# A change to a kernel

A Trainium2 kernel in Tile for eight cores. Each change is traced through the code before it is run; then its result is given, and at the end why.

## The kernel

This version passes the check below. Parts that the changes do not touch are left out, as marked.

~~~python
from concourse import bass, mybir
from concourse.masks import make_identity
F32 = mybir.dt.float32
BF = mybir.dt.bfloat16
AF = mybir.ActivationFunctionType
OP = mybir.AluOpType
AX = mybir.AxisListType
G8 = [list(range(8))]
EPS = 1e-5
C0 = 40.0
C1 = 46.0
I32 = mybir.dt.int32
XTH = 127.0
BIG = 30000.0
# ... lines 15 to 17 left out
class K:
    def __init__(self, tc, ins, outs):
        self.tc, self.nc, self.ins, self.out = tc, tc.nc, ins, outs[0]
    def sb(self, shape, dt, name, bufs=None, tag=None):
        return self.pool.tile(shape, dt, name=name, tag=tag or name, bufs=bufs or 1)
    def ps(self, tag, shape, dt=F32):
        return self.pp.tile(shape, dt, name=tag, tag=tag, bufs={"s": 3, "acc": 2, "m": 3}[tag])
    def loads(self):
        nc, ins = self.nc, self.ins
        nc.scalar.preload_act_table_set("natural_log_exp_and_others")
        x = ins["L0_attn_x"]
        self.xo = self.sb([128, 2, 128], BF, "xo")
        nc.sync.dma_start(out=self.xo[:], in_=x[0, :, :].rearrange("(t p) c -> p t c", p=128))
        self.Wa = Wa = ins["L0_attn_W_attn"][:, :].rearrange("(s t p) c -> p s t c", p=128, s=3)
# ... lines 32 to 35 left out
        self.col = {}
        r = 0
        for nm, n in (("L0_attn_b_attn", 24), ("L1_attn_bd", 1), ("L1_attn_D", 1), ("L1_attn_ln2_g", 1), ("L1_attn_ln2_b", 1), ("L1_attn_b1", 4)):
# ... lines 39 to 44 stand in the diff
            nc.gpsimd.tensor_copy(out=self.wa[0:1, k, 2, 0:1], in_=self.xnoT[0:1, 0:1])
# ... lines 46 to 57 stand in the diff
        self.wbg = self.sb([40, 128], BF, "wbg")
        nc.sync.dma_start(out=self.wbg[0:32, :], in_=ins["L1_attn_Wbc"][:, :])
        nc.sync.dma_start(out=self.wbg[32:40, :], in_=ins["L1_ffn_gate_W"][:, :])
        self.bbc = self.sb([32, 1], BF, "bbc")
        nc.sync.dma_start(out=self.bbc[:], in_=ins["L1_attn_bbc"][:].unsqueeze(1))
        self.gb = self.sb([128, 2, 128], BF, "gb")
        nc.sync.dma_start(out=self.gb[:, 0, :], in_=ins["L1_attn_ln1_g"][:].unsqueeze(0).to_broadcast([128, 128]))
# ... lines 65 to 74 stand in the diff
        self.mw3 = self.sb([128, 9, 512], BF, "mw3")
        self.mw2 = self.sb([128, 9, 4, 128], BF, "mw2")
        gate = self.cr[0:1, 0, 0:1]
        for t in (self.mw1[0:1, 0, 0:1], self.mw1[0:1, 4, 0:1], self.mw1[0:1, 8, 0:1], self.mw3[0:1, 0, 0:1], self.mw3[0:1, 4, 0:1], self.mw3[0:1, 8, 0:1],
                  self.mw2[0:1, 0, 0, 0:1], self.mw2[0:1, 4, 0, 0:1], self.mw2[0:1, 8, 0, 0:1]):
            nc.gpsimd.tensor_copy(out=t, in_=gate)
        for dst, e, s in ((self.mw1, "L1_ffn_w1_e", "L1_ffn_w1_s"), (self.mw3, "L1_ffn_w3_e", "L1_ffn_w3_s")):
            nc.sync.dma_start(out=dst[:, 8, :].rearrange("d (n f) -> d n f", n=8), in_=ins[s][:, :, :].rearrange("n d f -> d n f"))
            for h in range(2):
                nc.sync.dma_start(out=dst[:, 4 * h:4 * h + 4, :], in_=ins[e][4 * h:4 * h + 4].rearrange("e d f -> d e f"))
        nc.sync.dma_start(out=self.mw2[:, 8, :, :], in_=ins["L1_ffn_w2_s"][:, :, :].rearrange("n f d -> (n f) d").rearrange("(p k) d -> p k d", k=4))
        for h in range(2):
            nc.sync.dma_start(out=self.mw2[:, 4 * h:4 * h + 4, :, :], in_=ins["L1_ffn_w2_e"][4 * h:4 * h + 4].rearrange("e (p k) d -> p e k d", k=4))
    def consts(self):
        nc = self.nc
        self.idb = self.sb([128, 128], BF, "idb")
# ... lines 91 to 93 left out
        self.one = self.sb([128, 512], BF, "one")
# ... lines 95 to 99 left out
        self.Lo = self.sb([128, 128], BF, "Lo")
        nc.gpsimd.affine_select(out=self.Lo[:], in_=self.one[:, 0:128], pattern=[[-1, 128]], compare_op=OP.is_gt, fill=0.0, base=0, channel_multiplier=1)
        self.S = self.sb([128, 2, 4, 128], BF, "S")
        nc.vector.memset(self.S[:, 0, 1, :], 0.0)
        self.e127 = self.sb([128, 1], BF, "e127")
# ... lines 105 to 108 left out
        t0 = self.sb([128, 16], F32, "t0")
# ... lines 110 to 117 left out
        self.nz = self.lt[:, 0:1]
# ... lines 119 to 130 left out
        self.c0c = self.sb([128, 2], F32, "c0c")
# ... lines 132 to 148 left out
    def part1(self):
        nc, tc = self.nc, self.tc
        mvo, rso = self.layernorm(self.xo, 2, "o")
        self.xno = self.sb([128, 2, 132], BF, "xno")
# ... lines 153 to 155 left out
        self.xnoT = self.sb([128, 256], BF, "xnoT")
        pt = self.ps("m", [128, 256], BF)
        for k in range(2):
            nc.tensor.transpose(pt[:, k * 128:k * 128 + 128], self.xno[:, k, 0:128], self.idb[:])
        nc.vector.tensor_copy(out=self.xnoT[:], in_=pt[:])
        self.xnT = self.sb([128, 8, 256], BF, "xnT")
        self.xn = self.sb([128, 8, 2, 132], BF, "xn")
        self.loads_w()
        with tc.collective(replica_groups=G8, shared_outs=[self.xnT[:]], sems=1) as cc:
# ... lines 165 to 183 stand in the diff
        nc.tensor.matmul(ph[:, 0:128], lhsT=wk0, rhs=wq0, start=True, stop=True)
        nc.tensor.matmul(ph[:, 128:129], lhsT=wq0, rhs=bk0, start=True, stop=True)
        nc.tensor.matmul(ph[:, 129:130], lhsT=wk0, rhs=bq0, start=True, stop=True)
        nc.tensor.matmul(ph[:, 130:131], lhsT=bk0.to_broadcast([64, 128]), rhs=bq0, start=True, stop=True)
        H0 = self.sb([128, 128], BF, "H0")
        vv = self.sb([128, 3], F32, "vv")
        vb = self.sb([128, 2], BF, "vb")
# ... lines 191 to 196 stand in the diff
            xs = self.xnoT[:, a * 128:a * 128 + 128]
            nc.tensor.matmul(pw[:, 256 + a:257 + a], lhsT=xs, rhs=vb[:, 1:2], start=True, stop=True)
# ... lines 199 to 204 left out
        nc.vector.tensor_scalar_mul(out=nab[:], in0=ab[:, 0:2], scalar1=-1.0)
# ... lines 206 to 231 stand in the diff
                for h in range(2):
                    b = 2 * g + h
                    src = pS[:, h * 256:h * 256 + 256]
                    if h == 0:
                        jk = self.sb([128, 256], BF, "jk0", bufs=2)
                        nc.scalar.activation(out=jk[:], in_=src, func=AF.Relu, bias=ab[:, a:a + 1], accum_out=bsum[:, a, b:b + 1])
# ... lines 238 to 272 stand in the diff
            for h in range(2):
                nc.tensor.matmul(pq[:, h, :], lhsT=self.GT[:, 2 * t + h, :], rhs=self.xnoT[:], start=True, stop=True)
            for h in range(2):
                o = self.qp[:, :, 2 * t + h, :]
                i_ = pq[:, h, :].rearrange("p (q i) -> p q i", q=2)
                if h == 0:
                    nc.vector.tensor_scalar_add(out=o, in0=i_, scalar1=self.gh[:, 2 * t + h:2 * t + h + 1])
                else:
                    nc.scalar.activation(out=o, in_=i_, func=AF.Identity, bias=self.gh[:, 2 * t + h:2 * t + h + 1])
    def prep_pool(self):
        nc = self.nc
        self.wv = wv = self.sb([128, 8, 128], BF, "wv")
        nc.gpsimd.tensor_sub(out=wv[:, :, 0:127], in0=self.wa[:, 2, :, 0:127], in1=self.wa[:, 2, :, 127:128].to_broadcast([128, 8, 127]))
        nc.gpsimd.tensor_copy(out=wv[:, :, 127], in_=self.colb[:, 16:24])
        dn = self.sb([128, 128], BF, "dn")
        nc.gpsimd.tensor_scalar_mul(out=dn[:], in0=self.idb[:], scalar1=self.cols[:, self.col["L1_attn_D"]:][:, 0:1])
        cd = self.col["L1_attn_bd"]
        self.fl = []
        self.wf = wf = self.sb([128, 4, 128], BF, "wf")
# ... lines 292 to 325 stand in the diff
        nc.tensor.transpose(pt[:, 1, 32:72], self.wbg[:], self.idb[0:40, 0:40])
        self.wfT = self.sb([128, 4, 128], BF, "wfT")
# ... lines 328 to 356 stand in the diff
        nc.gpsimd.tensor_mul(out=t[0:n], in0=w, in1=self.gb[0:n, 0, :])
        nc.gpsimd.tensor_sub(out=out[:, 0:127], in0=t[0:n, 0:127], in1=t[0:n, 127:128].to_broadcast([n, 127]))
    def fold2(self, out, w, bias, n):
        nc = self.nc
        c = self.sb([128, 1], F32, "fc", bufs=2)
        j = self.sb([128, 128], F32, "fj", bufs=2)
        nc.vector.scalar_tensor_tensor(out=j[0:n], in0=w, scalar=1.0, in1=self.gb[0:n, 1, :], op0=OP.mult, op1=OP.mult, accum_out=c[0:n])
        if bias is None:
# ... lines 365 to 367 left out
    def etile(self, u, q, ks, bias, tag):
        nc = self.nc
        pf = self.ps(tag, [128, 128])
        if q == 1 and ks != 1:
            nc.tensor.matmul(pf[:], lhsT=self.S[:, 0, ks, :], rhs=self.one[:, 0:128], start=True, stop=False)
            nc.tensor.matmul(pf[:], lhsT=self.S[:, 1, ks, :], rhs=self.U[:], start=False, stop=True)
        else:
            nc.tensor.matmul(pf[:], lhsT=self.S[:, q, ks, :], rhs=self.U[:], start=True, stop=True)
# ... lines 376 to 409 stand in the diff
        nc.scalar.activation(out=bd[:, 1, :], in_=bd[:, 0, :], func=AF.Exp, bias=self.epsc[:, 4:5])
        nc.vector.tensor_single_scalar(out=bd[:, 1, :], in_=bd[:, 1, :], scalar=2.8e-10, op=OP.max)
        nc.vector.tensor_tensor(out=bd[:, 1, :], in0=pn[:, 1, :], in1=bd[:, 1, :], op=OP.is_ge)
# ... lines 413 to 441 stand in the diff
        T = lambda shape, dt, name: self.sb(shape, dt, name, tag=tags.get(name))
# ... lines 443 to 446 left out
        nc.vector.tensor_scalar(out=ip[:, 0:1], in0=ip[:, 0:1], scalar1=256.0, scalar2=self.p0[:], op0=OP.mult, op1=OP.add)
# ... lines 448 to 456 left out
        S = T([128, 2, 2048], BF, "Sx")
        xT = self.xnT[:].rearrange("p a b -> p (a b)")
        for q in range(2):
            for c in range(4):
                cs = slice(512 * c, 512 * c + 512)
# ... lines 462 to 470 left out
        pb = T([128, 2048], BF, "pbx")
# ... lines 472 to 474 left out
        yT = T([128, 128], BF, "yTx")
        dg = T([128, 2, 128], BF, "dgx")
        for q in range(2):
            ipq = ip[:, q:q + 1]
            nc.vector.tensor_scalar(out=N[:], in0=jpos[:], scalar1=ipq, scalar2=-1e30, op0=OP.is_gt, op1=OP.mult)
            for c in range(4):
                cs = slice(512 * c, 512 * c + 512)
# ... lines 482 to 501 left out
            px = self.ps("m", [128, 128])
# ... lines 503 to 505 left out
            for h in range(16):
                for c in range(4):
                    cs = slice(512 * c, 512 * c + 512)
# ... lines 509 to 515 left out
                py = self.ps("acc", [128, 128])
                for g in range(4):
                    pt = self.ps("s", [128, 4, 128], BF)
# ... lines 519 to 521 left out
                for b in range(16):
                    nc.tensor.matmul(py[:], lhsT=pT[:, b, :], rhs=self.xn[:, b // 2, b % 2, 0:128], start=b == 0, stop=b == 15)
                nc.vector.tensor_scalar_mul(out=yb[:], in0=py[:], scalar1=sc[:, 3:4])
                nc.vector.memset(yb[:, 127:128], 1.0)
                pt = self.ps("s", [128, 128], BF)
                nc.tensor.transpose(pt[:], yb[:], self.idb[:])
                nc.vector.tensor_copy(out=yT[:], in_=pt[:])
                nc.tensor.matmul(px[:], lhsT=yT[:], rhs=self.M[:, h, :], start=False, stop=h == 15)
# ... lines 530 to 537 stand in the diff
        crf = crm[:].rearrange("p c a -> p (c a)")
# ... lines 539 to 542 left out
        nc.vector.tensor_tensor_scan(out=alc[:, 1:16], data0=self.one[:, 0:15], data1=al[:, 0:15], initial=0.0, op0=OP.mult, op1=OP.add)
        pp_ = self.ps("acc", [128, 17])
        nc.tensor.matmul(pp_[:, 0:16], lhsT=self.U[:], rhs=al[:], start=True, stop=False)
        nc.tensor.matmul(pp_[:, 0:16], lhsT=self.one[:, 0:128], rhs=alc[:], start=False, stop=True)
        self.po = po = self.sb([128, 16], F32, "po")
# ... lines 548 to 625 stand in the diff
            self.zb = self.sb([128, 2, 128], BF, "zb")
# ... lines 627 to 629 left out
        st = self.sb([128, 6], F32, "nst", bufs=2)
        mv = self.sb([128, 2], F32, "nmv", bufs=2)
        rs = self.sb([128, 2], F32, "nrs", bufs=2)
        nc.vector.bn_stats(out=st[:], in_=self.x1[:, q, :])
# ... lines 634 to 648 left out
    def ssm(self):
# ... lines 650 to 655 left out
        pb = self.ps("s", [32, 256])
        nc.tensor.matmul(pb[:], lhsT=self.wfT[:, 1, 0:32], rhs=zbT[:], start=True, stop=True)
        px = self.ps("s", [128, 256])
# ... lines 659 to 683 left out
        self.py = self.ps("acc", [128, 256])
# ... lines 685 to 703 left out
    def send_state(self):
        nc, tc = self.nc, self.tc
        self.sr = self.sb([128, 8, 2, 16], F32, "sr")
        with tc.collective(replica_groups=G8, shared_outs=[self.sr[:]], sems=1) as cc:
            (r,) = cc.sems
            inc = cc.remote_dma_broadcast_einops(self.sr[:], self.stt[:, 0:2, :], remote_sem=r, repeat="R p a n -> S p R a n")
            cc.wait_inc(r, inc, acquire=[self.sr[:]])
# ... lines 711 to 776 left out
    def logits(self):
        nc = self.nc
        self.lg, self.nm, self.mk = [], [], []
        for q in range(2):
            pl = self.ps("m", [128, 8])
# ... lines 782 to 793 left out
    def gates(self):
# ... lines 795 to 809 left out
        gT = self.sb([8, 256], BF, "gT")
# ... lines 811 to 815 left out
        self.pf = self.ps("acc", [128, 2, 128])
# ... lines 817 to 844 left out
    def final(self):
        nc, tc = self.nc, self.tc
        every = self.sb([128, 8, 2, 128], BF, "every")
        with tc.collective(replica_groups=G8, shared_outs=[every[:]], sems=1) as cc:
            (r,) = cc.sems
            inc = cc.remote_dma_broadcast_einops(every[:], self.fin[:], remote_sem=r, repeat="R p t c -> S p R t c")
            cc.wait_inc(r, inc, acquire=[every[:]])
        nc.sync.dma_start(out=self.out[0, :, :].rearrange("(r p) c -> p r c", p=128), in_=every[:].rearrange("p r t c -> p (r t) c"))
    def dump(self, name, ap):
        d = self.nc.dram_tensor("dbg_" + name, list(ap.shape), ap.dtype)
        self.nc.sync.dma_start(out=d[tuple(slice(None) for _ in ap.shape)], in_=ap)
DEBUG = False
def kernel(tc, ins, outs):
    k = K(tc, ins, outs)
    with tc.sbuf_pool(name="sb", bufs=1) as pool, tc.psum_pool(name="ps", bufs=1) as pp:
# ... lines 860 to 877 stand in the diff
        k.l1_norm(1)
        with tc.manual_schedule(engines={mybir.EngineType.Activation, mybir.EngineType.DVE}):
# ... lines 880 to 907 left out
~~~

## The check

Each version is built for the chip and then run in the instruction-level simulator with its race detector on. The run must end, and the outputs must be finite and agree with the reference within bounds. A version can fail by a data race, a semaphore race, a deadlock, NaN or inf, wrong values, a read of memory that it has not written, or a refusal by the build. The simulator fills memory that was never written with NaN and refuses most reads of bytes that still belong to an earlier tile. Tile gives a tile its slot at its first write; tiles of one tag take their slots in the order in which the code first writes them, while other ready work may be reordered; a deadlock over slots is found when the kernel is built.

## Change 1, to the kernel above

~~~diff
--- before.py
+++ after.py
@@ -39,6 +39,15 @@
             nc.sync.dma_start(out=self.rows[r:r + n, :], in_=ins[nm][:].rearrange("(t p) -> t p", p=128))
             self.col[nm] = r
             r += n
+        self.loads_a()
+    def loads_a(self):
+        nc, ins = self.nc, self.ins
+        self.wp = self.sb([128, 1024], BF, "wp")
+        nc.sync.dma_start(out=self.wp[:], in_=ins["L0_attn_W_proj"][:, :])
+        self.w1n = self.sb([128, 4, 128], BF, "w1n")
+        nc.sync.dma_start(out=self.w1n[:], in_=ins["L1_attn_W1"][:, :].rearrange("(k p) c -> p k c", p=128))
+        self.w2n = self.sb([128, 512], BF, "w2n")
+        nc.sync.dma_start(out=self.w2n[:], in_=ins["L1_attn_W2"][:, :])
     def loads_w(self):
         nc, ins, Wa = self.nc, self.ins, self.Wa
         for k in range(3):
@@ -46,12 +55,6 @@
         nc.sync.dma_start(out=self.wa[:, 0, 1:, :], in_=Wa[:, 0, 1:, :])
         nc.sync.dma_start(out=self.wa[:, 1, 1:, :], in_=Wa[:, 1, 1:, :])
         nc.sync.dma_start(out=self.wa[:, 2, :, :], in_=Wa[:, 2, :, :])
-        self.wp = self.sb([128, 1024], BF, "wp")
-        nc.sync.dma_start(out=self.wp[:], in_=ins["L0_attn_W_proj"][:, :])
-        self.row1 = self.sb([1, 3, 128], BF, "row1")
-        nc.sync.dma_start(out=self.row1[:, 0, :], in_=ins["L0_attn_b_proj"][:].unsqueeze(0))
-        for q in range(2):
-            nc.sync.dma_start(out=self.row1[:, 1 + q, :], in_=ins["L1_attn_b2"][:].unsqueeze(0))
         self.wm = self.sb([128, 2, 128], BF, "wm")
         nc.sync.dma_start(out=self.wm[:, 0, :], in_=ins["L0_ffn_weight"][:, :])
         nc.sync.dma_start(out=self.wm[:, 1, :], in_=ins["L1_attn_Wd"][:, :])
@@ -65,10 +68,10 @@
         nc.sync.dma_start(out=self.gb[:, 1, :], in_=ins["L1_attn_ln1_b"][:].unsqueeze(0).to_broadcast([128, 128]))
         self.alog = self.sb([128, 16], BF, "alog")
         nc.sync.dma_start(out=self.alog[:], in_=ins["L1_attn_A_log"][:, :])
-        self.w1n = self.sb([128, 4, 128], BF, "w1n")
-        nc.sync.dma_start(out=self.w1n[:], in_=ins["L1_attn_W1"][:, :].rearrange("(k p) c -> p k c", p=128))
-        self.w2n = self.sb([128, 512], BF, "w2n")
-        nc.sync.dma_start(out=self.w2n[:], in_=ins["L1_attn_W2"][:, :])
+        self.row1 = self.sb([1, 3, 128], BF, "row1")
+        nc.sync.dma_start(out=self.row1[:, 0, :], in_=ins["L0_attn_b_proj"][:].unsqueeze(0))
+        for q in range(2):
+            nc.sync.dma_start(out=self.row1[:, 1 + q, :], in_=ins["L1_attn_b2"][:].unsqueeze(0))
     def loads_moe(self):
         nc, ins = self.nc, self.ins
         self.mw1 = self.sb([128, 9, 512], BF, "mw1")
@@ -165,19 +168,12 @@
             (ra,) = cc.sems
             ia = cc.remote_dma_broadcast_einops(self.xnT[:], self.xnoT[:], remote_sem=ra, repeat="R p f -> S p R f")
             cc.wait_inc(ra, ia, acquire=[self.xnT[:]])
-        with tc.collective(replica_groups=G8, shared_outs=[self.xn[:]], sems=1) as cc:
-            (rb,) = cc.sems
-            ib = cc.remote_dma_broadcast_einops(self.xn[:], self.xno[:], remote_sem=rb, repeat="R p t c -> S p R t c")
-            cc.wait_inc(rb, ib, acquire=[self.xn[:]])
         pc = self.ps("m", [128, 40], BF)
         nc.tensor.transpose(pc[:], self.rows[:], self.idb[0:40, 0:40])
         self.cols = self.sb([128, 40], F32, "cols")
         nc.vector.tensor_copy(out=self.cols[:], in_=pc[:])
         self.colb = self.sb([128, 40], BF, "colb")
         nc.vector.tensor_copy(out=self.colb[:], in_=pc[:])
-        self.vo = self.sb([128, 2, 128], BF, "vo")
-        nc.gpsimd.tensor_copy(out=self.vo[:, :, 0:127], in_=self.xno[:, :, 0:127])
-        nc.gpsimd.memset(self.vo[:, :, 127:128], 1.0)
         wq0, wk0 = self.wa[0:64, 0, 0, :], self.wa[0:64, 1, 0, :]
         bq0, bk0 = self.colb[0:64, 0:1], self.colb[0:64, 8:9]
         ph = self.ps("m", [128, 132])
@@ -191,6 +187,7 @@
         nc.vector.tensor_scalar_mul(out=H0[:], in0=ph[:, 0:128], scalar1=0.125)
         nc.vector.tensor_scalar_mul(out=vv[:], in0=ph[:, 128:131], scalar1=0.125)
         nc.vector.tensor_copy(out=vb[:], in_=vv[:, 0:2])
+        h2 = self.heads_a([0])
         pw = self.ps("m", [128, 264])
         nc.tensor.matmul(pw[:, 0:256], lhsT=H0[:], rhs=self.xnoT[:], start=True, stop=True)
         for a in range(2):
@@ -206,26 +203,21 @@
         self.alpha = ab[:, 2:4]
         ab256 = self.sb([128, 2], F32, "ab256")
         nc.vector.tensor_scalar_mul(out=ab256[:], in0=ab[:, 0:2], scalar1=256.0)
-        self.heads_qp([0])
-        psS = self.ps("m", [128, 2, 256])
-        for q in range(2):
-            nc.tensor.matmul(psS[:, q, :], lhsT=self.qp[:, q, 0, :], rhs=self.xnoT[:], start=True, stop=True)
-        for q in range(2):
-            o = self.S[:, q, 0:q + 1, :]
-            nc.scalar.activation(out=o.rearrange("p a j -> p (a j)"), in_=psS[:, q, 0:128 * (q + 1)], func=AF.Relu, bias=self.alpha[:, q:q + 1])
-        for q in range(2):
-            nc.vector.tensor_mul(out=self.S[:, q, q, :], in0=self.S[:, q, q, :], in1=self.Lo[:])
-        nc.vector.tensor_scalar_mul(out=self.S[:, :, 0, 0:1], in0=self.S[:, :, 0, 0:1], scalar1=self.nz)
-        pcs = self.ps("m", [128, 2])
-        for a in range(2):
-            for q in range(2):
-                nc.tensor.matmul(pcs[:, a:a + 1], lhsT=self.S[:, q, a, :], rhs=self.one[:, 0:1], start=q == 0, stop=q == 1)
-        cs = self.sb([128, 2], F32, "cs")
-        nc.vector.tensor_copy(out=cs[:], in_=pcs[:])
-        send = self.sb([128, 8, 2], F32, "send")
-        nc.vector.memset(send[:], 0.0)
+        self.heads_b([0], *h2)
+        self.prep_wp()
         bsum = self.sb([128, 2, 8], F32, "bsum")
         for g in range(4):
+            if g == 1:
+                psS = self.ps("m", [128, 2, 256])
+                for q in range(2):
+                    nc.tensor.matmul(psS[:, q, :], lhsT=self.qp[:, q, 0, :], rhs=self.xnoT[:], start=True, stop=True)
+            if g == 2:
+                for q in range(2):
+                    o = self.S[:, q, 0:q + 1, :]
+                    nc.scalar.activation(out=o.rearrange("p a j -> p (a j)"), in_=psS[:, q, 0:128 * (q + 1)], func=AF.Relu, bias=self.alpha[:, q:q + 1])
+                for q in range(2):
+                    nc.vector.tensor_mul(out=self.S[:, q, q, :], in0=self.S[:, q, q, :], in1=self.Lo[:])
+                nc.vector.tensor_scalar_mul(out=self.S[:, :, 0, 0:1], in0=self.S[:, :, 0, 0:1], scalar1=self.nz)
             for a in range(2):
                 pS = self.ps("s", [128, 512])
                 nc.tensor.matmul(pS[:], lhsT=wT[:, a * 128:a * 128 + 128], rhs=self.xnT[:, 2 * g:2 * g + 2, :].rearrange("p a c -> p (a c)"), start=True, stop=True)
@@ -238,35 +230,53 @@
                     else:
                         jk = self.sb([128, 256], BF, "jk1", bufs=2)
                         nc.vector.tensor_scalar(out=jk[:], in0=src, scalar1=nab[:, a:a + 1], scalar2=0.0, op0=OP.max, op1=OP.add, accum_out=bsum[:, a, b:b + 1])
+        pcs = self.ps("m", [128, 2])
+        for a in range(2):
+            for q in range(2):
+                nc.tensor.matmul(pcs[:, a:a + 1], lhsT=self.S[:, q, a, :], rhs=self.one[:, 0:1], start=q == 0, stop=q == 1)
+        cs = self.sb([128, 2], F32, "cs")
+        nc.vector.tensor_copy(out=cs[:], in_=pcs[:])
+        send = self.sb([128, 8, 2], F32, "send")
+        nc.vector.memset(send[:], 0.0)
         for a in range(2):
             nc.vector.tensor_scalar_add(out=bsum[:, a, 1:8:2], in0=bsum[:, a, 1:8:2], scalar1=ab256[:, a:a + 1])
             nc.vector.tensor_mul(out=bsum[:, a, :], in0=bsum[:, a, :], in1=self.gt[:])
             nc.vector.tensor_tensor_scan(out=send[:, 1:8, a], data0=self.one[:, 0:7], data1=bsum[:, a, 0:7], initial=cs[:, a:a + 1], op0=OP.mult, op1=OP.add)
         nc.vector.tensor_scalar_mul(out=send[:, :, 0], in0=send[:, :, 0], scalar1=self.kmask[:])
-        self.prep_pool()
+        with tc.collective(replica_groups=G8, shared_outs=[self.xn[:]], sems=1) as cc:
+            (rb,) = cc.sems
+            ib = cc.remote_dma_broadcast_einops(self.xn[:], self.xno[:], remote_sem=rb, repeat="R p t c -> S p R t c")
+            cc.wait_inc(rb, ib, acquire=[self.xn[:]])
         self.cr = self.sb([128, 8, 2], F32, "cr")
         with tc.collective(replica_groups=G8, shared_outs=[self.cr[:]], sems=1) as cc:
             (r,) = cc.sems
             inc = cc.remote_dma_broadcast_einops(self.cr[:], send[:], remote_sem=r, rearrange="R p S f -> S p R f")
             cc.wait_inc(r, inc, acquire=[self.cr[:]])
-    def heads_qp(self, pairs):
+    def heads_a(self, pairs):
         nc = self.nc
         if not hasattr(self, "qp"):
             self.qp = self.sb([128, 2, 16, 128], BF, "qp", tag="s8c")
             self.GT = self.sb([128, 16, 128], BF, "GT")
             self.gh = self.sb([128, 16], F32, "gh")
-        n = len(pairs)
-        t0 = pairs[0]
         pg = [self.ps("s", [128, 512]) for _ in range(2)]
         pv = [self.ps("m", [128, 8]) for _ in range(2)]
         for k, t in enumerate(pairs):
             for h in range(2):
                 s = slice(64 * h, 64 * h + 64)
                 nc.tensor.matmul(pg[h][:, k * 128:k * 128 + 128], lhsT=self.wa[s, 0, t, :], rhs=self.wa[s, 1, t, :], start=True, stop=True)
+        for k, t in enumerate(pairs):
+            for h in range(2):
+                s = slice(64 * h, 64 * h + 64)
                 nc.tensor.matmul(pv[h][:, k:k + 1], lhsT=self.wa[s, 1, t, :], rhs=self.colb[s, t:t + 1], start=True, stop=True)
+        return pg, pv
+    def heads_b(self, pairs, pg, pv):
+        nc = self.nc
+        n, t0 = len(pairs), pairs[0]
         for h in range(2):
             hs = slice(2 * t0 + h, 2 * (t0 + n), 2)
             (nc.scalar.mul if h else nc.vector.tensor_scalar_mul)(self.GT[:, hs, :], pg[h][:, 0:n * 128].rearrange("p (t c) -> p t c", c=128), 0.125)
+        for h in range(2):
+            hs = slice(2 * t0 + h, 2 * (t0 + n), 2)
             nc.vector.tensor_scalar_mul(out=self.gh[:, hs], in0=pv[h][:, 0:n], scalar1=0.125)
         for t in pairs:
             pq = self.ps("m", [128, 2, 256])
@@ -292,34 +302,63 @@
         for k, (w, n, bias) in enumerate(((self.wm[:, 1, :], 128, self.cols[:, cd:cd + 1]), (self.wbg[0:32, :], 32, self.bbc[:]), (self.idb[:], 128, None), (dn[:], 128, None))):
             self.fold(wf[0:n, k, :], w, n)
             self.fl.append((wf[0:n, k, :], w, n, bias))
-    def prep_proj(self):
-        nc = self.nc
-        wv = self.wv
-        wpT = self.sb([128, 8, 128], BF, "wpT")
+    def prep_wp(self):
+        nc = self.nc
+        self.wpT = self.sb([128, 8, 128], BF, "wpT")
         for g in range(2):
             pt = self.ps("m", [128, 4, 128], BF)
             for k in range(4):
                 nc.tensor.transpose(pt[:, k, :], self.wp[:, (4 * g + k) * 128:(4 * g + k + 1) * 128], self.idb[:])
-            nc.vector.tensor_copy(out=wpT[:, 4 * g:4 * g + 4, :], in_=pt[:])
+            nc.vector.tensor_copy(out=self.wpT[:, 4 * g:4 * g + 4, :], in_=pt[:])
+    def prep_w(self):
+        nc = self.nc
+        pt = self.ps("m", [128, 128], BF)
+        nc.tensor.transpose(pt[:], self.wm[:, 0, :], self.idb[:])
+        self.sgT = self.sb([128, 128], BF, "sgT")
+        nc.scalar.sign(out=self.sgT[:], in_=pt[:])
+        g2 = self.cols[:, self.col["L1_attn_ln2_g"]:][:, 0:1]
+        b2c = self.colb[:, self.col["L1_attn_ln2_b"]:][:, 0:1]
+        pt = self.ps("m", [128, 4, 128], BF)
+        for k in range(4):
+            nc.tensor.transpose(pt[:, k, :], self.w1n[:, k, :], self.idb[:])
+        w1T = self.sb([128, 4, 128], BF, "w1T")
+        nc.scalar.copy(out=w1T[:], in_=pt[:])
+        self.w1g = self.sb([128, 4, 128], BF, "w1g")
+        nc.vector.tensor_scalar_mul(out=self.w1g[:], in0=pt[:], scalar1=g2)
+        pt = self.ps("m", [128, 4, 128], BF)
+        for k in range(4):
+            nc.tensor.transpose(pt[:, k, :], self.w2n[:, k * 128:k * 128 + 128], self.idb[:])
+        self.w2T = self.sb([128, 4, 128], BF, "w2T")
+        nc.scalar.copy(out=self.w2T[:], in_=pt[:])
+        pb = self.ps("m", [128, 4])
+        for k in range(4):
+            nc.tensor.matmul(pb[:, k:k + 1], lhsT=w1T[:, k, :], rhs=b2c, start=True, stop=True)
+        self.b1c = self.sb([128, 4], F32, "b1c")
+        c1 = self.col["L1_attn_b1"]
+        nc.vector.tensor_add(out=self.b1c[:], in0=pb[:], in1=self.cols[:, c1:c1 + 4])
+    def prep_proj(self):
+        nc = self.nc
+        wv = self.wv
         self.M = self.sb([128, 16, 128], BF, "M")
         for g in range(2):
-            pm = [self.ps("s", [128, 512]) for _ in range(2)]
+            pm = [self.ps("m", [128, 512]) for _ in range(2)]
             for k in range(4):
                 t = 4 * g + k
                 for h in range(2):
                     s = slice(64 * h, 64 * h + 64)
-                    nc.tensor.matmul(pm[h][:, k * 128:k * 128 + 128], lhsT=wv[s, t, :], rhs=wpT[s, t, :], start=True, stop=True)
+                    nc.tensor.matmul(pm[h][:, k * 128:k * 128 + 128], lhsT=wv[s, t, :], rhs=self.wpT[s, t, :], start=True, stop=True)
             for h in range(2):
                 nc.vector.tensor_copy(out=self.M[:, 8 * g + h:8 * g + 8:2, :], in_=pm[h][:].rearrange("p (t o) -> p t o", o=128))
     def prep_l1(self):
         nc = self.nc
-        pt = self.ps("m", [128, 128], BF)
-        nc.tensor.transpose(pt[:], self.wm[:, 0, :], self.idb[:])
-        self.sgT = self.sb([128, 128], BF, "sgT")
-        nc.scalar.sign(out=self.sgT[:], in_=pt[:])
+        self.A = self.sb([128, 16], F32, "A")
+        nc.scalar.activation(out=self.A[:], in_=self.alog[:], func=AF.Exp)
+        nc.vector.tensor_scalar_mul(out=self.A[:], in0=self.A[:], scalar1=-1.0)
         wf = self.wf
         for out, w, n, bias in self.fl:
             self.fold2(out, w, bias, n)
+    def prep_l1b(self):
+        nc, wf = self.nc, self.wf
         pt = self.ps("m", [128, 4, 128], BF)
         for k, n in ((0, 128), (1, 32), (2, 128), (3, 128)):
             nc.tensor.transpose(pt[:, k, 0:n], wf[0:n, k, :], self.idb[0:n, 0:n])
@@ -328,29 +367,6 @@
         nc.vector.tensor_copy(out=self.wfT[:, 0, :], in_=pt[:, 0, :])
         nc.vector.tensor_copy(out=self.wfT[:, 1, 0:72], in_=pt[:, 1, 0:72])
         nc.vector.tensor_copy(out=self.wfT[:, 2:4, :], in_=pt[:, 2:4, :])
-        self.A = self.sb([128, 16], F32, "A")
-        nc.scalar.activation(out=self.A[:], in_=self.alog[:], func=AF.Exp)
-        nc.vector.tensor_scalar_mul(out=self.A[:], in0=self.A[:], scalar1=-1.0)
-        g2 = self.cols[:, self.col["L1_attn_ln2_g"]:][:, 0:1]
-        b2c = self.colb[:, self.col["L1_attn_ln2_b"]:][:, 0:1]
-        pt = self.ps("m", [128, 4, 128], BF)
-        for k in range(4):
-            nc.tensor.transpose(pt[:, k, :], self.w1n[:, k, :], self.idb[:])
-        w1T = self.sb([128, 4, 128], BF, "w1T")
-        nc.vector.tensor_copy(out=w1T[:], in_=pt[:])
-        self.w1g = self.sb([128, 4, 128], BF, "w1g")
-        nc.vector.tensor_scalar_mul(out=self.w1g[:], in0=pt[:], scalar1=g2)
-        pb = self.ps("m", [128, 4])
-        for k in range(4):
-            nc.tensor.matmul(pb[:, k:k + 1], lhsT=w1T[:, k, :], rhs=b2c, start=True, stop=True)
-        self.b1c = self.sb([128, 4], F32, "b1c")
-        c1 = self.col["L1_attn_b1"]
-        nc.vector.tensor_add(out=self.b1c[:], in0=pb[:], in1=self.cols[:, c1:c1 + 4])
-        pt = self.ps("m", [128, 4, 128], BF)
-        for k in range(4):
-            nc.tensor.transpose(pt[:, k, :], self.w2n[:, k * 128:k * 128 + 128], self.idb[:])
-        self.w2T = self.sb([128, 4, 128], BF, "w2T")
-        nc.vector.tensor_copy(out=self.w2T[:], in_=pt[:])
     def fold(self, out, w, n):
         nc = self.nc
         t = self.sb([128, 128], F32, "ft", bufs=2)
@@ -376,34 +392,36 @@
         nc.scalar.activation(out=self.E[:, u, :], in_=pf[:], func=AF.Exp, bias=bias, scale=-1.0)
         if q == ks:
             nc.vector.tensor_mul(out=self.E[:, u, :], in0=self.E[:, u, :], in1=self.Ui[:])
-    def unit(self, u, q, keysT):
-        nc = self.nc
-        for g in range(4):
-            hs = slice(4 * g, 4 * g + 4)
-            psc = self.ps("s", [128, 512])
-            nc.tensor.matmul(psc[:], lhsT=keysT, rhs=self.qp[:, q, hs, :].rearrange("p h i -> p (h i)"), start=True, stop=True)
-            pr = self.sb([128, 4, 128], BF, "pr", bufs=4)
-            nc.scalar.activation(out=pr[:].rearrange("p h i -> p (h i)"), in_=psc[:], func=AF.Exp, bias=self.c0c[:, 1:2])
-            nc.vector.tensor_mul(out=self.P[:, u, hs, :], in0=pr[:], in1=self.E[:, u, :].unsqueeze(1).to_broadcast([128, 4, 128]))
-    def part2(self):
-        own = ((0, 0, 0), (1, 1, 0), (2, 1, 1))
-        for u, q, ks in own:
-            self.etile(u, q, ks, self.c0c[:, 0:1], "m")
-        for u, q, ks in own:
-            self.unit(u, q, self.xnoT[:, ks * 128:ks * 128 + 128])
+    def chunk(self, u, q, keysT, g):
+        nc = self.nc
+        hs = slice(4 * g, 4 * g + 4)
+        psc = self.ps("s", [128, 512])
+        nc.tensor.matmul(psc[:], lhsT=keysT, rhs=self.qp[:, q, hs, :].rearrange("p h i -> p (h i)"), start=True, stop=True)
+        pr = self.sb([128, 4, 128], BF, "pr", bufs=5)
+        nc.scalar.activation(out=pr[:].rearrange("p h i -> p (h i)"), in_=psc[:], func=AF.Exp, bias=self.c0c[:, 1:2])
+        self.pend.append(lambda: nc.vector.tensor_mul(out=self.P[:, u, hs, :], in0=pr[:], in1=self.E[:, u, :].unsqueeze(1).to_broadcast([128, 4, 128])))
+        self.flush(3)
+    def flush(self, keep=0):
+        while len(self.pend) > keep:
+            self.pend.pop(0)()
+    def squares(self, half):
+        if half == 0:
+            self.sq = self.sb([128, 2, 16, 128], BF, "sq", tag="h")
+        for q in range(2):
+            for g in range(2 * half, 2 * half + 2):
+                v = self.qp[:, q, 4 * g:4 * g + 4, :]
+                self.nc.gpsimd.tensor_mul(out=self.sq[:, q, 4 * g:4 * g + 4, :], in0=v, in1=v)
     def check_scores(self):
         nc = self.nc
-        sq = self.sb([128, 2, 16, 128], BF, "sq", tag="s8a")
-        for q in range(2):
-            for g in range(2):
-                v = self.qp[:, q, 8 * g:8 * g + 8, :]
-                nc.gpsimd.tensor_mul(out=sq[:, q, 8 * g:8 * g + 8, :], in0=v, in1=v)
-        pn = self.ps("m", [128, 2, 32])
+        sq = self.sq
+        pn = self.pn = self.small[:, 32:96].rearrange("p (a b) -> p a b", a=2)
         for q in range(2):
             for h in range(16):
                 nc.tensor.matmul(pn[:, 0, q * 16 + h:q * 16 + h + 1], lhsT=sq[:, q, h, :], rhs=self.one[:, 0:1], start=True, stop=True)
                 for u in ((0,), (1, 2))[q]:
                     nc.tensor.matmul(pn[:, 1, q * 16 + h:q * 16 + h + 1], lhsT=self.P[:, u, h, :], rhs=self.one[:, 0:1], start=u < 2, stop=u != 1)
+    def check_scores2(self):
+        nc, pn = self.nc, self.pn
         bd = self.sb([128, 2, 32], F32, "bd_")
         nc.scalar.activation(out=bd[:, 0, :], in_=pn[:, 0, :], func=AF.Ln, bias=self.epsc[:, 3:4], scale=128.5)
         nc.scalar.activation(out=bd[:, 0, :], in_=bd[:, 0, :], func=AF.Exp, scale=0.5)
@@ -413,29 +431,36 @@
         self.cok = self.sb([128, 4], F32, "cok")
         jk = self.sb([128, 32], F32, "cjk")
         nc.vector.scalar_tensor_tensor(out=jk[:], in0=bd[:, 0, :], scalar=86.0, in1=bd[:, 1, :], op0=OP.is_le, op1=OP.mult, accum_out=self.cok[:, 0:1])
-    def check_keys(self):
-        nc, tc = self.nc, self.tc
-        nz = self.sb([128, 7, 128], BF, "nz7")
+    def live_keys(self):
+        nc = self.nc
+        self.nzk = nz = self.sb([128, 7, 128], BF, "nz7")
         nc.vector.tensor_single_scalar(out=nz[:], in_=self.E[:], scalar=0.0, op=OP.is_gt)
-        pn = self.ps("m", [128, 2])
+    def count_keys(self):
+        nc, nz = self.nc, self.nzk
+        pn = self.kn = self.small[:, 96:98]
         for q in range(2):
             L = [u for u, uq in enumerate([0, 1, 1] + [x[1] for x in self.gu]) if uq == q]
             for n, u in enumerate(L):
                 nc.tensor.matmul(pn[:, q:q + 1], lhsT=nz[:, u, :], rhs=self.one[:, 0:1], start=n == 0, stop=n == len(L) - 1)
-        j2 = self.sb([128, 2], F32, "cj2")
-        nc.vector.tensor_scalar(out=j2[:], in0=pn[:], scalar1=408.5, scalar2=0.0, op0=OP.is_gt, op1=OP.add, accum_out=self.cok[:, 1:2])
-        j3 = self.sb([128, 16], F32, "cj3")
-        nc.vector.tensor_scalar(out=j3[:], in0=self.po[:], scalar1=256.5, scalar2=0.0, op0=OP.is_gt, op1=OP.add, accum_out=self.cok[:, 2:3])
-        nc.vector.tensor_scalar(out=self.cok[:, 0:1], in0=self.cok[:, 0:1], scalar1=-1.0, scalar2=32.0, op0=OP.mult, op1=OP.add)
-        bad = self.sb([128, 1], BF, "bad")
-        j4 = self.sb([128, 3], F32, "cj4")
-        nc.vector.tensor_scalar(out=j4[:], in0=self.cok[:, 0:3], scalar1=1.0, scalar2=0.0, op0=OP.mult, op1=OP.add, accum_out=self.cok[:, 3:4])
-        nc.vector.tensor_single_scalar(out=bad[:], in_=self.cok[:, 3:4], scalar=0.0, op=OP.is_gt)
-        pb = self.ps("m", [1, 1])
-        nc.tensor.matmul(pb[:], lhsT=bad[:], rhs=self.one[:, 0:1], start=True, stop=True)
-        fl = self.sb([1, 1], I32, "fl")
-        nc.vector.tensor_single_scalar(out=fl[:], in_=pb[:], scalar=1.0, op=OP.min)
-        self.flag = nc.values_load(fl[0:1, 0:1], min_val=0, max_val=1)
+    def check_keys(self, step):
+        nc, tc = self.nc, self.tc
+        if step == 0:
+            pn = self.kn
+            j2 = self.sb([128, 2], F32, "cj2")
+            nc.vector.tensor_scalar(out=j2[:], in0=pn[:], scalar1=408.5, scalar2=0.0, op0=OP.is_gt, op1=OP.add, accum_out=self.cok[:, 1:2])
+            j3 = self.sb([128, 16], F32, "cj3")
+            nc.vector.tensor_scalar(out=j3[:], in0=self.po[:], scalar1=256.5, scalar2=0.0, op0=OP.is_gt, op1=OP.add, accum_out=self.cok[:, 2:3])
+            nc.vector.tensor_scalar(out=self.cok[:, 0:1], in0=self.cok[:, 0:1], scalar1=-1.0, scalar2=32.0, op0=OP.mult, op1=OP.add)
+            bad = self.bad = self.sb([128, 1], BF, "bad")
+            j4 = self.sb([128, 3], F32, "cj4")
+            nc.vector.tensor_scalar(out=j4[:], in0=self.cok[:, 0:3], scalar1=1.0, scalar2=0.0, op0=OP.mult, op1=OP.add, accum_out=self.cok[:, 3:4])
+            nc.vector.tensor_single_scalar(out=bad[:], in_=self.cok[:, 3:4], scalar=0.0, op=OP.is_gt)
+        else:
+            pb = self.ps("s", [1, 1])
+            nc.tensor.matmul(pb[:], lhsT=self.bad[:], rhs=self.one[:, 0:1], start=True, stop=True)
+            fl = self.sb([1, 1], I32, "fl")
+            nc.vector.tensor_single_scalar(out=fl[:], in_=pb[:], scalar=1.0, op=OP.min)
+            self.flag = nc.values_load(fl[0:1, 0:1], min_val=0, max_val=1)
     def exact(self):
         nc, tc = self.nc, self.tc
         tags = {"jpos": "h", "Sx": "s8a", "Nx": "s8b", "pbx": "gbc"}
@@ -530,8 +555,6 @@
             nc.vector.tensor_copy(out=self.x1[:, q, :], in_=px[:])
     def gather(self):
         nc = self.nc
-        self.E = self.sb([128, 7, 128], BF, "E")
-        self.P = self.sb([128, 7, 16, 128], BF, "P")
         crm = self.sb([128, 8, 2], F32, "crm")
         nc.vector.tensor_mul(out=crm[:], in0=self.cr[:], in1=self.lt[:].unsqueeze(2).to_broadcast([128, 8, 2]))
         nc.vector.tensor_add(out=crm[:], in0=crm[:], in1=self.binv[:].unsqueeze(2).to_broadcast([128, 8, 2]))
@@ -548,78 +571,159 @@
         nc.vector.scalar_tensor_tensor(out=po[:], in0=pp_[:, 0:16], scalar=1.0, in1=al[:], op0=OP.add, op1=OP.mult)
         nc.vector.tensor_copy(out=self.xn[:, :, :, 128], in_=crm[:])
         nc.vector.tensor_sub(out=self.xn[:, :, :, 129], in0=crm[:], in1=self.xn[:, :, :, 128])
+    def gather2(self, fill):
+        nc, po = self.nc, self.po
         sel = self.sb([128, 16, 256], BF, "sel", tag="s8b")
-        pg = self.ps("acc", [128, 2, 132])
+        self.pg = pg = [self.ps("acc", [128, 132]) for _ in range(2)]
         for b in range(16):
             nc.vector.tensor_scalar(out=sel[:, b, :], in0=self.io[:], scalar1=po[:, b:b + 1], scalar2=None, op0=OP.is_equal)
+            for s in range(2):
+                nc.tensor.matmul(pg[s][:], lhsT=sel[:, b, s * 128:s * 128 + 128], rhs=self.xn[:, b // 2, b % 2, :], start=b == 0, stop=b == 15)
+            if b % 2 == 1 and fill:
+                fill.pop(0)()
+    def gather3(self):
+        nc, pg = self.nc, self.pg
+        self.vg = self.sb([128, 2, 128], BF, "vg")
+        cg = self.sb([128, 2, 4], F32, "cg")
         for s in range(2):
-            for b in range(16):
-                nc.tensor.matmul(pg[:, s, :], lhsT=sel[:, b, s * 128:s * 128 + 128], rhs=self.xn[:, b // 2, b % 2, :], start=b == 0, stop=b == 15)
-        self.vg = self.sb([128, 2, 128], BF, "vg")
-        nc.vector.tensor_copy(out=self.vg[:], in_=pg[:, :, 0:128])
-        cg = self.sb([128, 2, 4], F32, "cg")
-        nc.vector.tensor_copy(out=cg[:], in_=pg[:, :, 128:132])
-        self.bg = self.sb([128, 2], F32, "bg")
-        nc.vector.tensor_add(out=self.bg[:], in0=cg[:, :, 0], in1=cg[:, :, 1])
-        nc.vector.scalar_tensor_tensor(out=self.bg[:], in0=cg[:, :, 2], scalar=BIG, in1=self.bg[:], op0=OP.mult, op1=OP.subtract)
-        nc.vector.tensor_scalar_add(out=self.bg[:], in0=self.bg[:], scalar1=C0 - BIG)
+            nc.vector.tensor_copy(out=self.vg[:, s, :], in_=pg[s][:, 0:128])
+            nc.vector.tensor_copy(out=cg[:, s, :], in_=pg[s][:, 128:132])
         self.xgT = self.sb([128, 256], BF, "xgT")
         pt = self.ps("acc", [128, 256], BF)
         for s in range(2):
             nc.tensor.transpose(pt[:, s * 128:s * 128 + 128], self.vg[:, s, :], self.idb[:])
         nc.vector.tensor_copy(out=self.xgT[:], in_=pt[:])
+        self.bg = self.sb([128, 2], F32, "bg")
+        nc.vector.tensor_add(out=self.bg[:], in0=cg[:, :, 0], in1=cg[:, :, 1])
+        nc.vector.scalar_tensor_tensor(out=self.bg[:], in0=cg[:, :, 2], scalar=BIG, in1=self.bg[:], op0=OP.mult, op1=OP.subtract)
+        nc.vector.tensor_scalar_add(out=self.bg[:], in0=self.bg[:], scalar1=C0 - BIG)
         nc.vector.memset(self.vg[:, :, 127:128], 1.0)
         for q in range(2):
             psS = self.ps("acc", [128, 256])
             nc.tensor.matmul(psS[:], lhsT=self.qp[:, q, 0, :], rhs=self.xgT[:], start=True, stop=True)
             nc.scalar.activation(out=self.S[:, q, 2:4, :].rearrange("p a j -> p (a j)"), in_=psS[:], func=AF.Relu, bias=self.alpha[:, q:q + 1])
         nc.vector.memset(self.S[:, :, 2, 0:1], 0.0)
-        n = 3
-        self.gu = []
-        for q in range(2):
-            for s in range(2):
-                self.etile(n, q, 2 + s, self.bg[:, s:s + 1], "acc")
-                self.gu.append((n, q, s))
-                n += 1
-    def part3(self):
-        nc = self.nc
-        units = {0: [(0, self.vo[:, 0, :])], 1: [(1, self.vo[:, 0, :]), (2, self.vo[:, 1, :])]}
-        for u, q, s in self.gu:
-            units[q].append((u, self.vg[:, s, :]))
-        yT = self.sb([128, 2, 16, 128], BF, "yT", tag="s8a")
-        self.x1 = self.sb([128, 2, 128], F32, "x1")
-        lr = self.sb([128, 2, 16], F32, "lr")
-        on = self.sb([128, 2, 16, 128], BF, "on", tag="s8b")
-        for u, q, s in self.gu:
-            self.unit(u, q, self.xgT[:, s * 128:s * 128 + 128])
-        for q in range(2):
-            pl = self.ps("m", [128, 16])
-            for g in range(4):
-                hs = slice(4 * g, 4 * g + 4)
-                py = self.ps("acc", [128, 512])
-                L = units[q]
-                for n, (u, v) in enumerate(L):
-                    nc.tensor.matmul(py[:], lhsT=v, rhs=self.P[:, u, hs, :].rearrange("p h i -> p (h i)"), start=n == 0, stop=n == len(L) - 1)
-                o = yT[:, q, hs, :].rearrange("p h i -> p (h i)")
-                if g % 2 == 0:
-                    nc.scalar.copy(out=o, in_=py[:])
-                else:
-                    nc.vector.tensor_copy(out=o, in_=py[:])
-                po = self.ps("m", [128, 4, 128])
-                for k in range(4):
-                    h = 4 * g + k
-                    nc.tensor.matmul(pl[:, h:h + 1], lhsT=yT[:, q, h, :], rhs=self.e127[:], start=True, stop=True)
-                    nc.tensor.matmul(po[:, k, :], lhsT=yT[:, q, h, :], rhs=self.M[:, h, :], start=True, stop=True)
-                nc.vector.reciprocal(out=lr[:, q, hs], in_=pl[:, hs])
-                nc.vector.tensor_mul(out=on[:, q, hs, :], in0=po[:], in1=lr[:, q, hs].unsqueeze(2).to_broadcast([128, 4, 128]))
-            px = self.ps("m", [128, 128])
-            nc.tensor.matmul(px[:], lhsT=self.xnoT[:, q * 128:q * 128 + 128], rhs=self.sgT[:], start=True, stop=False)
-            nc.tensor.matmul(px[:], lhsT=self.idb[:], rhs=self.xo[:, q, :], start=False, stop=False)
-            nc.tensor.matmul(px[:], lhsT=self.one[0:1, 0:128], rhs=self.row1[:, 0, :], start=False, stop=False)
-            for h in range(16):
-                nc.tensor.matmul(px[:], lhsT=self.idb[:], rhs=on[:, q, h, :], start=False, stop=h == 15)
-            nc.vector.tensor_copy(out=self.x1[:, q, :], in_=px[:])
-        self.lr = lr
+    def gather4(self, q):
+        if q == 0:
+            self.gu = [(3, 0, 0), (4, 0, 1), (5, 1, 0), (6, 1, 1)]
+        for u, uq, s in self.gu:
+            if uq == q:
+                self.etile(u, q, 2 + s, self.bg[:, s:s + 1], "acc")
+    def values(self, q, g):
+        nc = self.nc
+        L = {0: [(0, self.vo[:, 0, :])], 1: [(1, self.vo[:, 0, :]), (2, self.vo[:, 1, :])]}[q] + [(u, self.vg[:, s, :]) for u, uq, s in self.gu if uq == q]
+        if (q, g) == (0, 0):
+            self.yT = self.sb([128, 2, 16, 128], BF, "yT", tag="s8a")
+            self.x1 = self.sb([128, 2, 128], F32, "x1")
+            self.lr = self.sb([128, 2, 16], F32, "lr")
+            self.on = self.sb([128, 2, 16, 128], BF, "on", tag="s8b")
+            self.pl = self.small[:, 0:32].rearrange("p (a b) -> p a b", a=2)
+            self.pos = {}
+        hs = slice(4 * g, 4 * g + 4)
+        py = self.ps("acc", [128, 512])
+        for n, (u, v) in enumerate(L):
+            nc.tensor.matmul(py[:], lhsT=v, rhs=self.P[:, u, hs, :].rearrange("p h i -> p (h i)"), start=n == 0, stop=n == len(L) - 1)
+        o = self.yT[:, q, hs, :].rearrange("p h i -> p (h i)")
+        if q == 1 or g % 2 == 0:
+            nc.scalar.copy(out=o, in_=py[:])
+        else:
+            nc.vector.tensor_copy(out=o, in_=py[:])
+    def values2(self, q, g):
+        nc = self.nc
+        self.pos[q, g] = po = self.ps("m", [128, 4, 128])
+        for k in range(4):
+            h = 4 * g + k
+            nc.tensor.matmul(self.pl[:, q, h:h + 1], lhsT=self.yT[:, q, h, :], rhs=self.e127[:], start=True, stop=True)
+        for k in range(4):
+            h = 4 * g + k
+            nc.tensor.matmul(po[:, k, :], lhsT=self.yT[:, q, h, :], rhs=self.M[:, h, :], start=True, stop=True)
+    def values3(self, q, g):
+        nc, lr = self.nc, self.lr
+        hs = slice(4 * g, 4 * g + 4)
+        nc.vector.reciprocal(out=lr[:, q, hs], in_=self.pl[:, q, hs])
+        nc.vector.tensor_mul(out=self.on[:, q, hs, :], in0=self.pos[q, g][:], in1=lr[:, q, hs].unsqueeze(2).to_broadcast([128, 4, 128]))
+    def rows_out(self, q):
+        nc = self.nc
+        px = self.ps("s", [128, 128])
+        nc.tensor.matmul(px[:], lhsT=self.xnoT[:, q * 128:q * 128 + 128], rhs=self.sgT[:], start=True, stop=False)
+        nc.tensor.matmul(px[:], lhsT=self.idb[:], rhs=self.xo[:, q, :], start=False, stop=False)
+        nc.tensor.matmul(px[:], lhsT=self.one[0:1, 0:128], rhs=self.row1[:, 0, :], start=False, stop=False)
+        for h in range(16):
+            nc.tensor.matmul(px[:], lhsT=self.idb[:], rhs=self.on[:, q, h, :], start=False, stop=h == 15)
+        nc.vector.tensor_copy(out=self.x1[:, q, :], in_=px[:])
+    def attention(self):
+        nc = self.nc
+        self.part1()
+        self.vo = self.sb([128, 2, 128], BF, "vo")
+        nc.gpsimd.tensor_copy(out=self.vo[:, :, 0:127], in_=self.xno[:, :, 0:127])
+        nc.gpsimd.memset(self.vo[:, :, 127:128], 1.0)
+        P1, P2 = [1, 2, 3], [4, 5, 6, 7]
+        self.pend = []
+        kT = lambda ks: self.xnoT[:, ks * 128:ks * 128 + 128]
+        gT = lambda s: self.xgT[:, s * 128:s * 128 + 128]
+        own = ((0, 0, 0), (1, 1, 0), (2, 1, 1))
+        self.prep_w()
+        self.heads_b(P1, *self.heads_a(P1))
+        self.squares(0)
+        self.heads_b(P2, *self.heads_a(P2))
+        self.squares(1)
+        self.E = self.sb([128, 7, 128], BF, "E")
+        self.P = self.sb([128, 7, 16, 128], BF, "P")
+        for u, q, ks in own:
+            self.etile(u, q, ks, self.c0c[:, 0:1], "m")
+        self.prep_pool()
+        self.loads_moe()
+        chunks = [(lambda u=u, q=q, ks=ks, g=g: self.chunk(u, q, kT(ks), g)) for u, q, ks in own for g in range(4)]
+        for k in range(3):
+            chunks.pop(0)()
+        self.gather()
+        self.gather2(chunks)
+        self.gather3()
+        chunks.pop(0)()
+        self.gather4(0)
+        for c in chunks:
+            c()
+        self.gather4(1)
+        self.flush()
+        self.small = self.ps("m", [128, 128])
+        self.check_scores()
+        gu = self.gu
+        for g in range(2):
+            for u, q, s in gu[:2]:
+                self.chunk(u, q, gT(s), g)
+        self.prep_proj()
+        for g in range(2, 4):
+            for u, q, s in gu[:2]:
+                self.chunk(u, q, gT(s), g)
+        self.flush()
+        steps = [(q, g) for q in range(2) for g in range(4)]
+        for n in range(10):
+            if n == 4:
+                self.flush()
+            if n < 8:
+                self.values(*steps[n])
+            if n < 4:
+                for u, q, s in gu[2:]:
+                    self.chunk(u, q, gT(s), n)
+            if 1 <= n < 9:
+                self.values2(*steps[n - 1])
+            if n >= 2:
+                self.values3(*steps[n - 2])
+            if n == 0:
+                self.check_scores2()
+                self.live_keys()
+            if n == 3:
+                self.count_keys()
+            if n == 4:
+                self.prep_l1()
+            if n == 5:
+                self.check_keys(0)
+            if n == 7:
+                self.prep_l1b()
+            if n == 6:
+                self.rows_out(0)
+                self.check_keys(1)
+        self.rows_out(1)
     def l1_norm(self, q):
         nc = self.nc
         if q == 0:
@@ -860,18 +964,9 @@
         k.pool, k.pp = pool, pp
         k.loads()
         k.consts()
-        with tc.manual_schedule(engines={mybir.EngineType.Pool}):
-            k.part1()
-            k.heads_qp([1, 2, 3])
-            k.heads_qp([4, 5, 6, 7])
-            k.loads_moe()
-            k.gather()
-            k.part2()
-            k.prep_proj()
-            k.prep_l1()
-            k.check_scores()
-            k.check_keys()
-        k.part3()
+        ET = mybir.EngineType
+        with tc.manual_schedule(engines={ET.Pool, ET.DVE, ET.Activation, ET.PE}):
+            k.attention()
         with tc.If(k.flag != 0):
             k.exact()
         k.l1_norm(0)
~~~

### Trace

1. Hunks in order.
 - `loads_a` loads `wp`, `w1n`, `w2n` early; `row1` moves to the end of `loads_w`.
 - Part1: the `xn` collective moves to just before the `cr` collective, `vo` moves out, and `heads_qp` splits into `heads_a` (PSUM pg "s" x2, pv "m" x2) and `heads_b` (pq "m").
 - `psS` moves into the bsum loop; `pcs`, `cs` and `send` move after it.
 - `prep_wp`, `prep_w`, `prep_l1`, `prep_l1b` are carved from older functions; pm in `prep_proj` moves from "s" to "m".
 - `unit` becomes `chunk` with a pending list and `pr` bufs=5.
 - `sq` moves from tag "s8a" to "h". The pn, kn and pl accumulators share one "m" tile, `small`.
 - `gather` splits in four, with `pg` now two "acc" tiles.
 - `part3` becomes a pipeline of `values`, `values2`, `values3`, and Pool, DVE, ACT and PE are all scheduled manually.

2. Names and moved reads. `self.loads_a()` stands after the loop, at the loop's own level. `w1n` and `w2n` are read in `prep_w`, after `loads_a`; `wm`, `cols` and `colb` are written in `loads_w` and part1, both earlier. `wpT` is written in `prep_wp` inside part1 and read in `prep_proj`; `wv` comes from `prep_pool`, also earlier. `vo` is written after part1 and first read in `values`. `E` and `P` are created before the first `etile`. `gu` is set by `gather4(0)`, ahead of `count_keys` and `values`. `row1` is first read in `rows_out`. Every new name has an earlier writer.

3. With four engines in program order, can a slot wait form a cycle? That needs a new tile's first write ahead of the last read of the tile it replaces. Tag "m" in part1: pt, pc, ph, pv0, pv1, pw take slots 0,1,2,0,1,2. pw needs ph released; `H0[:]` and `vv[:]` read ph before `h2 = self.heads_a([0])`. The three live tiles are then pv0, pv1, pw. The lines between the pw matmuls and `nab` are left out and are not guessed at. `heads_b` reads `pv[h]` into `gh` before its first pq, so pq finds room. For P1 and P2 the order is the same: pv twice, read, then one pq at a time. `psS` is made at g == 1 and read at g == 2, with no other printed "m" tile between.

4. Tag "m" once `small` exists. It is first written in `check_scores` and last read in `values3(1,3)` at n=9. `prep_proj` holds two pm: three in all. At g=1 pm[0] needs the first copy of g=0, which is already emitted. In the pipeline at n=1, `values2(0,0)` makes one po. At n=2, `values2(0,1)` makes a second, then `values3(0,0)` frees the first: small plus two. At n=7, `values2(1,2)` makes po(1,2), `values3(1,1)` frees po(1,1), then `prep_l1b` takes the third slot and its three copies free it before n=8. At n=9 only `values3(1,3)` runs. The peak is exactly 3, so no cycle.

5. Tags "s" and "acc". pg holds two "s" tiles, read in `heads_b` before the pS loop; one psc is live per chunk, since its activation follows at once. px and pb at n=6 each have their reader next. For "acc", pp_ is read into `po` before gather2; pg takes both slots; the interleaved chunks use only "s" banks. `gather3` copies both pg tiles before pt, and later uses in `attention` are single.

6. Do the interleaved pg groups clear each other's written-bits? `pg = [self.ps("acc", [128, 132]) for _ in range(2)]` gives two tiles, and two live tiles never share a bank, so start at b=0 in one leaves the other alone. In `small`, pn for q=1 is `start=u < 2, stop=u != 1`: u=1 opens and u=2 closes on the next matmul. Each kn column is likewise an unbroken run over L. The Trainium skill's PSUM page says `first_mm` clears bits and not data, so finished pn, pl and kn columns survive later starts in that bank.

7. Bank sharing between engines: at n=2 PE writes pl columns 4..7, then DVE reads columns 0..3 of the same bank; `check_scores2` has ACT and DVE on pn before that. All of these are views of one tile, so Tile orders same-bank pairs of different engines within it. In `heads_a`, rows 0:64 write pg[0] and rows 64:128 write pg[1]; pv and pm are split by h the same way. Different row tiles therefore meet no common live bank.

8. Pending products. `chunk` binds u, q, hs and pr per call, so the lambdas are distinct. Before `flush(3)` at most 4 pr are pending, against 5 buffers. Own chunks: 3 popped, then one per odd b (8), then one after `gather3`: 12 of 12. The first full `flush` precedes `check_scores`, which reads P[0..2]. The second precedes `values(0,0)`, which reads P[0], P[3], P[4]. Chunks for units 5 and 6 are made at n=0..3, and `if n == 4: self.flush()` comes before `values(1,0)` reads them. E of a unit is written before its products: `gather4(0)` for 3 and 4, `gather4(1)` for 5 and 6, and `live_keys` comes after both.

9. Squares: half 0 covers heads 0..7, meaning pairs 0..3, done by `heads_b([0])` and P1; half 1 covers heads 8..15, from P2. PE reads all of `sq` later. The tag "h" reappears as `jpos` in `exact`, after that read. `on` replaces `sel` in s8b: its first write, at n=2, follows the pg matmuls. `yT` in s8a precedes `Sx`.

10. Rows. `rows_out(0)` at n=6 needs on(0,3), written by `values3(0,3)` at n=5. `rows_out(1)` follows n=9. `check_keys(0)` at n=5 uses kn from n=3 and `cok[:, 0:1]` from n=0; `self.po` remains the SBUF tile because `values2` binds only a local po. `self.flag` is set at n=6, ahead of `tc.If`.

11. Collectives. `xn` is first used in `gather`, after its `wait_inc` with acquire; nothing writes `xno` in between. `send` is complete before the `cr` broadcast. All cores run the same order, each group has its own semaphore, and the work ahead of them depends only on local loads and the `xnT` receive, so no cross-core cycle appears.

12. Operands and space. GpSimd gets only SBUF operands in `squares`, `fold` and `vo`. The new ACT copies read PSUM and write SBUF. DVE takes at most one PSUM tensor input in each moved op. `pr` grows by 1 KiB, and `sq` may enlarge "h", whose other sizes are left out; no total can be formed.

13. Weighing. No fault was reached. The tightest place is tag "m" with `small` held through the pipeline; emitting `values3(*steps[n - 2])` before the next trip's `values2` keeps it at three. The remaining doubt lies in unprinted lines and the SBUF total. The forecast is a pass.

Verdict before the run: it passes the check (chance of passing: 83 in 100).

### Result

The version passed the check.

## Why change 1 passed

A near version read memory that it had not written, or went out of bounds:

~~~text
concourse.bass_interp.WorkerFailure: Worker process crashed during simulation: 1 (exit code 1), 2 (exit code 1), 3 (exit code 1), 4 (exit code 1), 5 (exit code 1), 6 (exit code 1), 7 (exit code 1), 8 (exit code 1)
Worker 1 raised RuntimeError: Attempt to read data for sbuf tensor P_432 (id: 83) accessed memory that's uninitialized
(The other workers' errors are in this exception's `raised`, and on stderr.)
~~~

From that version to this one (the hunks that bear on the fault; 11 others are left out):

~~~diff
--- before.py
+++ after.py
@@ -394,5 +400,9 @@
         pr = self.sb([128, 4, 128], BF, "pr", bufs=5)
         nc.scalar.activation(out=pr[:].rearrange("p h i -> p (h i)"), in_=psc[:], func=AF.Exp, bias=self.c0c[:, 1:2])
-        (eng or nc.vector).tensor_mul(out=self.P[:, u, hs, :], in0=pr[:], in1=self.E[:, u, :].unsqueeze(1).to_broadcast([128, 4, 128]))
+        self.pend.append(lambda: nc.vector.tensor_mul(out=self.P[:, u, hs, :], in0=pr[:], in1=self.E[:, u, :].unsqueeze(1).to_broadcast([128, 4, 128])))
+        self.flush(3)
+    def flush(self, keep=0):
+        while len(self.pend) > keep:
+            self.pend.pop(0)()
     def squares(self, half):
         if half == 0:
@@ -645,29 +659,33 @@
         nc.gpsimd.memset(self.vo[:, :, 127:128], 1.0)
         P1, P2 = [1, 2, 3], [4, 5, 6, 7]
+        self.pend = []
         kT = lambda ks: self.xnoT[:, ks * 128:ks * 128 + 128]
         gT = lambda s: self.xgT[:, s * 128:s * 128 + 128]
         own = ((0, 0, 0), (1, 1, 0), (2, 1, 1))
+        self.prep_w()
         self.heads_b(P1, *self.heads_a(P1))
         self.squares(0)
+        self.heads_b(P2, *self.heads_a(P2))
+        self.squares(1)
         self.E = self.sb([128, 7, 128], BF, "E")
         self.P = self.sb([128, 7, 16, 128], BF, "P")
         for u, q, ks in own:
             self.etile(u, q, ks, self.c0c[:, 0:1], "m")
-        self.gather()
-        self.gather2([lambda u=u, q=q, ks=ks, g=g: self.chunk(u, q, kT(ks), g) for g in range(2) for u, q, ks in own])
-        self.heads_b(P2, *self.heads_a(P2))
-        self.squares(1)
         self.prep_pool()
         self.loads_moe()
+        chunks = [(lambda u=u, q=q, ks=ks, g=g: self.chunk(u, q, kT(ks), g)) for u, q, ks in own for g in range(4)]
+        for k in range(3):
+            chunks.pop(0)()
+        self.gather()
+        self.gather2(chunks)
         self.gather3()
-        for u, q, ks in own[:2]:
-            self.chunk(u, q, kT(ks), 2)
+        chunks.pop(0)()
         self.gather4(0)
-        for u, q, ks in ((2, 1, 1), (0, 0, 0)):
-            self.chunk(u, q, kT(ks), 2 if u == 2 else 3)
+        for c in chunks:
+            c()
         self.gather4(1)
+        self.flush()
+        self.small = self.ps("m", [128, 128])
         self.check_scores()
-        for u, q, ks in own[1:]:
-            self.chunk(u, q, kT(ks), 3)
         gu = self.gu
         for g in range(2):
~~~

The easiest place to break is the read of `P` in `check_scores`: for every head h in `range(16)` it takes `lhsT=self.P[:, u, h, :]` for u = 0, 1, 2. Each own unit must therefore have all four g chunks written first.

In the near version, 6 chunks (g 0 and 1) were filled in `gather2`. Then came units 0 and 1 at g 2, unit 2 at g 2 and unit 0 at g 3. That makes 10 of 12. `self.check_scores()` came next, and only afterwards `for u, q, ks in own[1:]:` with `self.chunk(u, q, kT(ks), 3)`. Heads 12 to 15 of units 1 and 2 were unwritten. The message names tensor `P_432` as uninitialized. It does not name the instruction, but in the printed order `check_scores` is the first read of `P`, and it stands ahead of those two chunks.

Here 3 + 8 + 1 = 12 chunks are issued before `check_scores`. Their products are now deferred through `self.pend`, and `self.flush(3)` leaves three pending. The `self.flush()` after `self.gather4(1)` emits those three. Dropping that line would leave unit 2 at g 1, 2 and 3 unwritten at the read (not run).

The deciding rule, that memory must be written before it is read, comes from the stated check and the message. The order itself comes from the code.

On a chip. No chip run of this version is shown, and a pass in the simulator leaves that open.

The trace in hindsight. Step 8 decided it: it counted "12 of 12" own chunks and placed the first full `flush` ahead of `check_scores`. That is the very order the near version lacked. The recounts hold: 4 pending products against 5 `pr` buffers, three "m" tiles at the peak, and `values2(1,2)` at n=7. Step 13 named tag "m" as tightest, while the near version failed at `P`, which step 8 had already closed. Step 3 left the lines between the `pw` matmuls and `nab` open, and step 12 left the SBUF total open. The pass settles both for the build and the simulator.

To carry over. When chunks of one tile are interleaved with other work, or their writes deferred in a list, count for each read the chunks it covers that are written before it, and find the flush that emits the deferred ones ahead of that read.
